# A change to a kernel

A Trainium2 kernel in raw Bass. Each change is traced through the code before it is run; then its result is given, and at the end why.

## The inputs

From the reference program:

~~~python
kernel_name = 'mk_conv_attn_hybrid_d2_conv_nchw512_r4_e61d72'
~~~

The reference program's inputs, by name, type and shape:

~~~text
x: float32 [32, 128, 32, 32]
L0_conv_norm_w: float32 [128]
L0_conv_norm_b: float32 [128]
L0_conv_qkv_w: float32 [384, 128]
L0_conv_qkv_b: float32 [384]
L0_conv_proj_w: float32 [128, 128]
L0_conv_proj_b: float32 [128]
L1_attn_wq_s: float32 [128, 128]
L1_attn_wk_s: float32 [128, 128]
L1_attn_wv_r: float32 [128, 32]
L1_attn_wq_r: float32 [128, 128]
L1_attn_wk_ret: float32 [16, 16]
L1_attn_w_out: float32 [128, 128]
L1_ffn_qidx: int32 [128, 128]
L1_ffn_scales: float32 [1024]
L1_ffn_W: float32 [128, 128]
~~~

## The kernel

This version passes the check below. Parts that the changes do not touch are left out, as marked.

~~~python
from contextlib import ExitStack
import numpy as np
import concourse.bass as bass
from concourse import mybir
F32 = mybir.dt.float32
F32R = mybir.dt.float32r
I32 = mybir.dt.int32
ALU = mybir.AluOpType
ACT = mybir.ActivationFunctionType
AXIS = mybir.AxisListType
P = 128
HALF = 512
HEADS = 8
HEAD_DIM = 16
RETRIEVERS = 2
PAIRS = HEADS // 2
GROUP = 4
QUAD = 32
GROUPS_L0 = 8
EPS = 1e-5
EXP_ARG_MAX = 80.0
NF4 = [-1.0, -0.6961928009986877, -0.5250730514526367, -0.39491748809814453, -0.28444138169288635,
       -0.18477343022823334, -0.09105003625154495, 0.0, 0.07958029955625534, 0.16093020141124725,
       0.24611230194568634, 0.33791524171829224, 0.44070982933044434, 0.5626170039176941,
       0.7229568362236023, 1.0]
NF4_BLOCK = 16
VECTOR_LINKS = 36
BANKS = 6
VECTOR_LOAD = {"turn_den": 0.4, "gate_arg": 2.2, "retrieve": 1.6, "out1": 3.5, "ffn": 2, "ln2_stats": 1.5,
               "ln1_stats": 1.5, "ln1_apply": 0.3, "ln2_apply": 0.3, "q0": 2.2, "k0": 2.2, "q1": 2, "k1": 2,
               "x_tokens": 2, "value0": 1.2, "max0": 2, "norm_stats": 2}
LAST_STEP_LOAD = 5
TENSOR_LOAD = {"den": 1.8, "turn_den": 0.9, "turn_u": 0.5, "rqk": 1.7, "mixed_channels": 0.9, "out1": 1.7, "ln2_channels": 0.9,
               "ffn": 1.7, "result": 0.9, "score0": 0.9, "value0": 1.75, "ln1_channels": 0.9, "q1": 1.7, "k1": 1.7,
               "rv": 1.7, "q0": 1.7, "k0": 1.7, "v0": 1.7, "max0": 0.45, "x_tokens": 0.9, "max_rows0": 0.9,
               "max_rows1": 0.45, "values": 0.95}
VALUES_AT = 0.3
SCORES_AT = 0.08
SCORES_SPREAD = 0.18
AHEAD = {"TAIL": -1, "HEAD": 0, "FRONT": 1, "NEXT": 2}
def banks_of(stage):
    return {
        "norm_group_mean": 1, "norm_group_var": 1, "q0": 2, "k0": 2, "v0": 2, "max0": 2, "max_rows0": 2,
        "score0": 1, "x_tokens": 2, "value0": 1, "ln1_channels": 2, "q1": 2, "k1": 2, "rv": 2,
        "scores": 1, "max1": 1, "max_rows1": 1, "rqk": 2, "den": 1, "mixed_channels": 2, "out1": 2,
        "ln2_channels": 2, "ffn": 2, "result": 2,
    }.get(stage, 0)
def schedule():
    steps = [[] for _ in range(32)]
    def put(step, image, stage, arg=0):
        steps[step].append((image, stage, arg))
    for phase in range(4):
        start = 8 * ((phase + 1) % 4)
        image = "HEAD" if phase < 3 else "TAIL"
        put(start + 1, image, "evict_u", phase)
        put(start + 1, image, "den", phase)
        turn = start + (2 if phase == 3 else 3)
        put(turn, image, "turn_den", phase)
        put(turn, image, "turn_u", phase)
        put(turn, image, "gate_arg", phase)
        put(turn + 1, image, "gate", phase)
        put(turn + 1, image, "retrieve", phase)
    put(1, "HEAD", "take_values")
    put(3, "HEAD", "rqk")
    put(4, "TAIL", "mixed_channels")
    put(5, "TAIL", "out1")
    put(5, "TAIL", "ln2_stats")
    for n in range(4):
        put(7 + n // 2, "TAIL", "ln2_apply", n)
        put(18, "FRONT", "ln1_apply", n)
    put(9, "TAIL", "ln2_channels")
    put(10, "TAIL", "ffn")
    put(12, "TAIL", "result")
    for n, step in enumerate((29, 30, 30, 31, 31, 0, 0, 1, 8, 9, 10, 11, 11, 12, 12, 13)):
        put(step, "NEXT" if step > 16 else "FRONT", "score0", n)
    for n, step in enumerate((2, 4, 6, 7, 13, 14, 15, 16)):
        put(step, "FRONT", "value0", n)
    put(16, "FRONT", "ln1_stats")
    put(19, "FRONT", "ln1_channels")
    put(20, "FRONT", "q1")
    put(21, "FRONT", "k1")
    put(23, "FRONT", "rv")
    put(15, "NEXT", "norm_stats")
    put(18, "NEXT", "norm_group_mean")
    put(19, "NEXT", "norm_group_var")
    put(20, "NEXT", "norm_apply")
    put(21, "NEXT", "q0")
    put(22, "NEXT", "k0")
    put(24, "NEXT", "v0")
    for n, step in enumerate((23, 23, 23, 24, 24, 25, 26, 26)):
        put(step, "NEXT", "max0", n)
    put(26, "NEXT", "x_tokens")
    put(28, "NEXT", "max_rows0")
    in_turn = []
    for phase in range(4):
        eight = range(8 * phase, 8 * phase + 8)
        ahead = (phase + 1) % 4
        image = "HEAD" if ahead else "FRONT"
        load = [sum(VECTOR_LOAD.get(stage, 0) for _, stage, _ in steps[step]) for step in eight]
        load[7] += LAST_STEP_LOAD
# ... lines 101 to 105 left out
        for n, step in enumerate(eight):
            maxima = [(image, "max1", (ahead, use)) for use in range(first, first + count[n])]
            first += count[n]
            early = [other for other in steps[step] if other[1] in ("gate", "evict_u", "take_values")]
            placed = [(0.0, one) for one in early]
            total = sum(TENSOR_LOAD.get(stage, 0) for _, stage, _ in steps[step]) or 1
            at = 0.0
            for one in steps[step]:
                if one[1] == "max_rows0":
                    placed.append((0.95, one))
                elif one[1] == "ln1_apply":
                    placed.append((0.1 + 0.22 * one[2], one))
                elif one[1] == "ln2_apply":
                    placed.append(((0.5, 0.65, 0.15, 0.35)[one[2]], one))
                elif one not in early:
                    placed.append((at / total, one))
                    at += TENSOR_LOAD.get(one[1], 0)
            behind = ("HEAD", "values", step - 1) if step else ("TAIL", "values", 31)
            placed.append((VALUES_AT if n else 0.02, behind))
# ... lines 125 to 132 left out
    def __init__(self):
        self.taken = 0
        self.looped = 0
    def take(self):
        bank, before = self.taken % BANKS, self.taken // BANKS + self.looped
        self.taken += 1
        return bank, before
    def skip(self, stage):
        self.taken += banks_of(stage)
class Links:
    def __init__(self, sem):
        self.sem = sem
        self.count = 0
        self.looped = 0
    def next(self):
        self.count += 1
        return self.count + self.looped
def wait(engine, sem, value):
    if not isinstance(value, int) or value > 0:
        engine.wait_ge(sem, value)
def in_order(engine, steps, images, stages, banks=None, links=None, first=None):
    def image_of(b, kinds):
        if first:
            first(b)
        for step in steps:
            for kind, stage, arg in step:
                if kind in kinds:
                    if stage in stages:
                        stages[stage](b + AHEAD[kind], arg)
                    elif banks:
                        banks.skip(stage)
    image_of(-2, ("NEXT",))
    image_of(-1, ("FRONT", "NEXT"))
    image_of(0, ("HEAD", "FRONT", "NEXT"))
    banks_per_image = sum(banks_of(stage) for step in steps for _, stage, _ in step)
    assert banks_per_image % BANKS == 0
    before = links.count if links else 0
    with engine.Fori(1, images - 2) as b:
        if banks:
            banks.looped = (b - 1) * (banks_per_image // BANKS)
        if links:
            links.looped = (b - 1) * VECTOR_LINKS
        image_of(b, tuple(AHEAD))
    if links:
        assert links.count - before == VECTOR_LINKS, links.count - before
        links.looped = (images - 4) * VECTOR_LINKS
    if banks:
        banks.looped = (images - 4) * (banks_per_image // BANKS)
    image_of(images - 2, ("HEAD", "TAIL", "FRONT"))
    image_of(images - 1, ("HEAD", "TAIL"))
    image_of(images, ("TAIL",))
def build(nc, x, norm_w, norm_b, qkv_w, qkv_b, proj_w, proj_b, wq_s, wk_s, wv_r, wq_r, wk_ret, w_out,
          qidx, scales, ffn_w, y):
    images, _, height, width = x.shape
    tokens = height * width
    tiles = tokens // P
    halves = tokens // HALF
    tiles_per_half = HALF // P
    scale0 = float(P) ** -0.5
    scale1 = float(HEAD_DIM) ** -0.5
    ring = 4
    phases = (HEADS // GROUP) * halves
    steps_per_image = phases * tiles
    adds = tiles - 2
    uses_per_phase = GROUP * tiles_per_half * halves
    stack_incs = 16 * 3 * 3 * (PAIRS // 2)
    x_dram = x.rearrange("b c h w -> b c (h w)")
    y_dram = y.rearrange("b c h w -> b c (h w)")
    with ExitStack() as ctx:
        def sb(name, shape, dtype=F32):
            return ctx.enter_context(nc.sbuf_tensor(name, shape, dtype))
        def psum(name, shape):
            return ctx.enter_context(nc.psum_tensor(name, shape, F32))
        def sem(name):
            return ctx.enter_context(nc.semaphore(name))
        ps_u = psum("ps_u", [P, HALF])
        ps_tok = psum("ps_tok", [P, HALF])
        ps_bank = psum("ps_bank", [P, BANKS, HALF])
        ident = sb("ident", [P, P])
        group_mean = sb("group_mean", [P, P])
        ones = sb("ones", [P, P])
        first_row = sb("first_row", [P, P], F32R)
        p0 = sb("p0", [P, tiles, HALF])
        setup_tiles = p0[:, :, :].rearrange("p a (b n) -> p (a b) n", n=P)
        qkv_rows = setup_tiles[:, 0:3, :]
        proj_rows, ffn_rows, wq_r_sb, wk_ret_blocks = (setup_tiles[:, n, :] for n in range(3, 7))
        bias_v, proj_bias, q_value, lora, lora_part = (setup_tiles[:, n, :] for n in range(7, 12))
        q_index = setup_tiles[:, 12, :].bitcast(I32)
# ... lines 221 to 228 left out
        wv_r_sb = sb("wv_r_sb", [P, RETRIEVERS * HEAD_DIM])
        wv_sb = sb("wv_sb", [P, 4, QUAD])
        w_out_sb = sb("w_out_sb", [P, P])
        norm_cols = sb("norm_cols", [P, 2])
# ... lines 233 to 262 left out
        rqk = sb("rqk", [P, tiles, P])
        p1 = sb("p1", [P, ring, GROUP, HALF])
        p_sum = sb("p_sum", [P, GROUP, HALF])
# ... lines 266 to 292 left out
        with nc.Block() as block:
            @block.sync
            def _(sp):
# ... lines 296 to 305 left out
                for to, source in loads:
                    sp.dma_start(to, source).then_inc(weights_loaded, 16)
                with nc.allow_non_contiguous_dma(reason="384 biases, once"):
                    sp.dma_start(qkv_bias[:, :], qkv_b.rearrange("(t o) -> o t", o=P)).then_inc(weights_loaded, 16)
# ... lines 310 to 316 left out
                def link(instruction):
                    instruction.then_inc(links.sem, 1)
                    pool.wait_ge(links.sem, links.next())
# ... lines 320 to 369 left out
                def link(instruction):
                    instruction.then_inc(links.sem, 1)
                    dve.wait_ge(links.sem, links.next())
# ... lines 373 to 399 left out
        def all_images():
# ... lines 401 to 411 left out
            value0_added = sem("value0_added")
            rqk_ready = sem("rqk_ready")
            den_inv_ready = sem("den_inv_ready")
            out1_added = sem("out1_added")
            dve_link = sem("dve_link")
            moments_ready = sem("moments_ready")
            spread_ready = sem("spread_ready")
            var_ready = [sem(f"var{n}_ready") for n in range(3)]
            rstd_ready = [sem(f"rstd{n}_ready") for n in range(3)]
            h_ready = sem("h_ready")
            hi_ready = [sem(f"hi{n}_ready") for n in range(2)]
            lo_ready = [sem(f"lo{n}_ready") for n in range(2)]
            v0_ready = sem("v0_ready")
            p0_ready = sem("p0_ready")
            x_used = sem("x_used")
            shift_ready = [sem(f"shift{n}_ready") for n in range(2)]
            normed_ready = [sem(f"normed{n}_ready") for n in range(2)]
            channels_ready = [sem(f"channels{n}_ready") for n in range(3)]
            rv_next_ready = sem("rv_next_ready")
            rv_ready = sem("rv_ready")
            p1_ready = sem("p1_ready")
            p1_summed = sem("p1_summed")
            values_done = sem("values_done")
            u_evicted = sem("u_evicted")
            p_sum_used = sem("p_sum_used")
            den_evicted = sem("den_evicted")
            gate_arg_ready = sem("gate_arg_ready")
            gate_exp_ready = sem("gate_exp_ready")
            mixed_ready = sem("mixed_ready")
            result_ready = sem("result_ready")
            out_ready = sem("out_ready")
            maxed = [sem(f"maxed{n}") for n in range(2)]
            max_ready = [sem(f"max{n}_ready") for n in range(2)]
            max_row_ready = [sem(f"max_row{n}_ready") for n in range(2)]
            stacked = [sem(f"stacked{n}") for n in range(2)]
            def sync_program(sp):
                def load(b):
                    wait(sp, x_used, halves * b)
                    sp.dma_start(x_sb[:, :], x_dram[bass.ds(b, 1), :, :].rearrange("b c n -> (b c) n"))\
                      .then_inc(x_loaded, 16)
                def stack(b, group):
                    sp.wait_ge(lo_ready[1], 2 * halves * (b + 1))
                    wait(sp, p1_ready, GROUP * (steps_per_image * (b - 1) + (group + 1) * steps_per_image // 2))
                    for pair in range(group * PAIRS // 2, (group + 1) * PAIRS // 2):
                        for part, (q_part, k_part) in enumerate(((q_hi, k_hi), (q_hi, k_lo), (q_lo, k_hi))):
                            sp.dma_start(q_stack[part * QUAD:(part + 1) * QUAD, pair, :].bitcast(F32),
                                         q_part[1][pair * QUAD:(pair + 1) * QUAD, :].bitcast(F32))\
                              .then_inc(stacked[group], 16)
                            for n in range(2):
                                at, row = pair * QUAD + n * HEAD_DIM, part * QUAD + n * HEAD_DIM
                                sp.dma_start(k_stack[row:row + HEAD_DIM, 2 * pair + n, :].bitcast(F32),
                                             k_part[1][at:at + HEAD_DIM, :].bitcast(F32))\
                                  .then_inc(stacked[group], 16)
                def store(b):
                    sp.wait_ge(out_ready, halves * (b + 1))
                    sp.dma_start(y_dram[bass.ds(b, 1), :, :].rearrange("b c n -> (b c) n"), out_sb[:, :])\
                      .then_inc(stored, 16)
                def hold(b):
                    sp.wait_ge(value0_added, tiles * (b + 1))
                    wait(sp, tokens_taken, 16 * b)
                    sp.dma_start(t_held[:, :, :], t_front[:, :, :]).then_inc(tokens_held, 16)
                def take(b):
                    sp.wait_ge(tokens_held, 16 * (b + 1))
                    wait(sp, out_ready, halves * b)
                    sp.dma_start(t_core[:, :, :], t_held[:, :, :]).then_inc(tokens_taken, 16)
                load(0)
# ... lines 478 to 501 left out
                take(images - 1)
                store(images - 1)
                sp.wait_ge(stored, 16 * (images + 1))
            def gpsimd_program(pool):
                def rstd0(b, arg):
                    pool.wait_ge(var_ready[0], b + 1)
                    pool.tensor_tensor(scale_shift0[:, 0:1], group0[:, 3:4], minus_half[:, 0:1], ALU.pow)\
                        .then_inc(rstd_ready[0], 1)
                def rstd_shift(n):
                    def stage(b, arg):
                        pool.wait_ge(var_ready[n + 1], b + 1)
                        pool.tensor_tensor(rstd1[:, n, :], var1[:, n, :], minus_half[:, 0:tiles], ALU.pow)\
                            .then_inc(rstd_ready[n + 1], 1)
                        pool.wait_ge(rstd_ready[n + 1], b + 1)
                        pool.tensor_tensor(shift1[:, n, :], mean1[:, n, :], rstd1[:, n, :], ALU.mult)\
                            .then_inc(shift_ready[n], 1)
                    return stage
                pool.memset(start_mark[:, :], 0.0).then_inc(stored, 16)
                def add_weights(b, step):
                    phase, key_tile = divmod(step, tiles)
                    if not 1 <= key_tile <= adds:
                        return
                    pool.wait_ge(p1_ready, GROUP * (steps_per_image * b + step + 1))
                    if key_tile == 1:
                        wait(pool, p_sum_used, phases * b + phase)
                    else:
                        pool.wait_ge(p1_summed, adds * (phases * b + phase) + key_tile - 1)
                    before = p1[:, (step - 1) % ring, :, :] if key_tile == 1 else p_sum[:, :, :]
                    pool.tensor_tensor(p_sum[:, :, :], before, p1[:, step % ring, :, :], ALU.add)\
                        .then_inc(p1_summed, 1)
                in_order(pool, steps, images, {"values": add_weights, "norm_group_var": rstd0,
                                               "ln1_stats": rstd_shift(0), "ln2_stats": rstd_shift(1)})
            def tensor_program(pe):
                banks = Banks()
                readers = []
                uses_before = []
                def open_bank(reader, value, *awaited):
                    bank, _ = banks.take()
                    if len(readers) >= BANKS and not any(readers[-BANKS][0] is sem for sem in awaited):
                        pe.wait_ge(*readers[-BANKS])
                    readers.append((reader, value))
                    return ps_bank[:, bank, :], bank_filled[bank]
                def first_of_image(b):
                    looped = not isinstance(b, int)
                    if looped or b == 0:
                        uses_before.append(len(readers))
                    if looped or b == images - 2:
                        image_0 = readers[slice(*uses_before)]
                        for reader, value in image_0[-BANKS:]:
                            each = sum(other is reader for other, _ in image_0)
                            readers.append((reader, value + (b - 1) * each))
                def group_mean_of(b, arg):
                    pe.wait_ge(moments_ready, b + 1)
                    out, filled = open_bank(spread_ready, 2 * (b + 1))
                    pe.matmul(out[:, 0:2], group_mean[:, :], moment0[:, :], start=True, stop=True)\
                      .then_inc(filled, 1)
                def group_var_of(b, arg):
                    pe.wait_ge(spread_ready, 2 * (b + 1))
                    out, filled = open_bank(var_ready[0], b + 1)
                    pe.matmul(out[:, 0:1], group_mean[:, :], spread0[:, :], start=True, stop=True)\
                      .then_inc(filled, 1)
                def project(weight, source, ready, count, reader, per_image, order):
                    def stage(b, arg):
                        pe.wait_ge(ready, count * (b + 1))
                        for half in range(halves):
                            out, filled = open_bank(reader, per_image * b + order + half + 1, ready)
                            pe.matmul(out, weight, source[:, half * HALF:(half + 1) * HALF],
                                      start=True, stop=True).then_inc(filled, 1)
                    return stage
                def project_tokens(weight, source, ready, count, reader):
                    def stage(b, arg):
                        pe.wait_ge(ready, count * (b + 1))
                        for half in range(halves):
                            out, filled = open_bank(reader, halves * b + half + 1, ready)
                            for i in range(tiles_per_half):
                                at = half * HALF + i * P
                                last = pe.matmul(out[:, i * P:(i + 1) * P], source[:, at:at + P], weight,
                                                 start=True, stop=True)
                            last.then_inc(filled, 1)
                    return stage
                def project_values(b, arg):
                    pe.wait_ge(channels_ready[0], halves * (b + 1))
                    for half in range(halves):
                        out, filled = open_bank(rv_next_ready, halves * b + half + 1, channels_ready[0])
                        for i in range(tiles_per_half):
                            at = (half * tiles_per_half + i) * P
                            last = pe.matmul(out[:, i * QUAD:i * QUAD + P], channels[:, at:at + P],
                                             wv_sb[:, :, :].rearrange("c a n -> c (a n)"), start=True, stop=True)
                        last.then_inc(filled, 1)
                def turn(source, ready, count, reader):
                    def stage(b, arg):
                        pe.wait_ge(ready, count * (b + 1))
                        for half in range(halves):
                            out, filled = open_bank(reader, halves * b + half + 1, ready)
                            for i in range(tiles_per_half):
                                last = pe.transpose(out[:, i * P:(i + 1) * P],
                                                    source[:, half * tiles_per_half + i, :], ident[:, :])
                            last.then_inc(filled, 1)
                    return stage
                def max0(b, i):
                    if i == 0:
                        pe.wait_ge(lo_ready[0], 2 * halves * (b + 1))
                    for half in range(halves):
                        out, filled = open_bank(maxed[0], halves * (tiles * b + i) + half + 1,
                                                *((lo_ready[0],) if i == 0 else ()))
                        pe.matmul(out, q_hi[0][:, i * P:(i + 1) * P], k_hi[0][:, half * HALF:(half + 1) * HALF],
                                  start=True, stop=True).then_inc(filled, 1)
                def max_rows0(b, arg):
                    pe.wait_ge(max_ready[0], b + 1)
                    for half in range(halves):
                        out, filled = open_bank(max_row_ready[0], halves * b + half + 1)
                        for i in range(tiles_per_half):
                            last = pe.transpose(out[0:QUAD, i * P:(i + 1) * P],
                                                max_cols0[:, half * tiles_per_half + i, :], ident[:, :])
                        last.then_inc(filled, 1)
                def score0(b, n):
                    half, key_tile = divmod(n, tiles)
                    if n == 0:
                        pe.wait_ge(max_row_ready[0], halves * (b + 1))
                    out, filled = open_bank(p0_ready, halves * tiles * b + n + 1, *((max_row_ready[0],) if n == 0 else ()))
                    keys, queries = slice(key_tile * P, (key_tile + 1) * P), slice(half * HALF, (half + 1) * HALF)
                    pe.matmul(out, k_hi[0][:, keys], q_hi[0][:, queries], start=True, stop=False)
                    pe.matmul(out, k_hi[0][:, keys], q_lo[0][:, queries], start=False, stop=False)
                    pe.matmul(out, first_row[:, :], max_row0[:, queries], start=False, stop=False)
                    pe.matmul(out, k_lo[0][:, keys], q_hi[0][:, queries], start=False, stop=True).then_inc(filled, 1)
                def value0(b, query_tile):
                    awaited = ()
                    if query_tile % tiles_per_half == 0:
# ... lines 630 to 632 left out
                        awaited = (v0_ready, p0_ready)
                    out, filled = open_bank(value0_added, tiles * b + query_tile + 1, *awaited)
                    at = query_tile % tiles_per_half * P
                    for key_tile in range(tiles):
                        last = pe.matmul(out[:, 0:P + 1], p0[:, key_tile, at:at + P], v0[:, key_tile, :],
                                         start=(key_tile == 0), stop=(key_tile == tiles - 1))
                    last.then_inc(filled, 1)
                def max1(b, arg):
                    phase, use = arg
                    group, q_half = divmod(phase, halves)
                    if use == 0:
                        pe.wait_ge(stacked[group], stack_incs * (b + 1))
                    i, n, half = use // (GROUP * halves), use // halves % GROUP, use % halves
                    head, at = group * GROUP + n, (q_half * tiles_per_half + i) * P
                    out, filled = open_bank(maxed[1], uses_per_phase * (phases * b + phase) + use + 1)
                    pe.matmul(out, q_stack[0:3 * QUAD, head // 2, at:at + P],
                              k_stack[0:3 * QUAD, head, half * HALF:(half + 1) * HALF],
                              start=True, stop=True).then_inc(filled, 1)
                def max_rows1(b, phase):
                    pe.wait_ge(max_ready[1], phases * b + phase + 1)
                    out, filled = open_bank(max_row_ready[1], phases * b + phase + 1)
                    for i in range(tiles_per_half):
                        last = pe.transpose(out[0:QUAD, i * P:(i + 1) * P], max_cols1[:, i, :], ident[:, :])
                    last.then_inc(filled, 1)
                def scores(b, arg):
                    step, n = arg
                    phase, key_tile = divmod(step, tiles)
                    group, half = divmod(phase, halves)
                    queries, keys = slice(half * HALF, (half + 1) * HALF), slice(key_tile * P, (key_tile + 1) * P)
                    awaited = ()
                    if key_tile == 0 and n == 0:
                        pe.wait_ge(max_row_ready[1], phases * b + phase + 1)
                        awaited = (max_row_ready[1],)
                    out, filled = open_bank(p1_ready, GROUP * (steps_per_image * b + step) + n + 1, *awaited)
                    head = GROUP * group + n
                    pe.matmul(out, k_stack[:, head, keys], q_stack[:, head // 2, queries], start=True, stop=True)\
                      .then_inc(filled, 1)
                def sum_values(b, step):
                    phase, key_tile = divmod(step, tiles)
                    if step == 0:
                        pe.wait_ge(rv_ready, b + 1)
                    if key_tile == 0:
                        wait(pe, u_evicted, phases * b + phase)
                    pe.wait_ge(p1_ready, GROUP * (steps_per_image * b + step + 1))
                    for n in range(GROUP):
                        last = pe.matmul(ps_u[n * QUAD:(n + 1) * QUAD, :], rv[:, key_tile, :],
                                         p1[:, step % ring, n, :], start=(key_tile == 0),
                                         stop=(key_tile == tiles - 1))
                    last.then_inc(values_done, 1)
                def den(b, phase):
                    pe.wait_ge(p1_summed, adds * (phases * b + phase + 1))
                    out, filled = open_bank(den_evicted, phases * b + phase + 1)
                    last_weights = p1[:, (phase * tiles + tiles - 1) % ring, :, :]
                    for source in (p_sum, last_weights):
                        for n in range(GROUP):
                            last = pe.matmul(out[n * QUAD:(n + 1) * QUAD, :], ones[:, 0:QUAD], source[:, n, :],
                                             start=(source is p_sum), stop=(source is last_weights))
                        last.then_inc(p_sum_used if source is p_sum else filled, 1)
                def turn_den(b, phase):
                    pe.wait_ge(den_evicted, phases * b + phase + 1)
                    wait(pe, mixed_ready, phases * b + phase)
                    for i in range(tiles_per_half):
                        last = pe.transpose(ps_tok[:, i * P:(i + 1) * P], den_sb[:, i * P:(i + 1) * P], ident[:, :])
                    last.then_inc(turned_den, 1)
                def turn_u(b, phase):
                    pe.wait_ge(u_evicted, phases * b + phase + 1)
                    pe.wait_ge(den_inv_ready, phases * b + phase + 1)
                    for i in range(tiles_per_half):
                        last = pe.transpose(ps_tok[:, i * P:(i + 1) * P], u_sb[:, i * P:(i + 1) * P], ident[:, :])
                    last.then_inc(turned_u, 1)
                stages = {
                    "norm_group_mean": group_mean_of, "norm_group_var": group_var_of,
                    "q0": project(qk_w[:, 0, :], work, h_ready, 1, lo_ready[0], 2 * halves, 0),
                    "k0": project(qk_w[:, 1, :], work, h_ready, 1, lo_ready[0], 2 * halves, halves),
                    "v0": project_tokens(value_w[:, :], work, h_ready, 1, v0_ready),
                    "max0": max0, "max_rows0": max_rows0, "score0": score0,
                    "x_tokens": turn(x_sb[:, :].rearrange("c (i n) -> c i n", n=P), x_loaded, 16, x_used),
                    "value0": value0,
                    "ln1_channels": turn(work_tok, normed_ready[0], 4, channels_ready[0]),
                    "q1": project(wq_sb[:, :], channels, channels_ready[0], halves, lo_ready[1], 2 * halves, 0),
                    "k1": project(wk_sb[:, :], channels, channels_ready[0], halves, lo_ready[1], 2 * halves, halves),
                    "rv": project_values,
                    "max1": max1, "max_rows1": max_rows1,
                    "rqk": project_tokens(gate_w[:, :], channels, channels_ready[0], halves, rqk_ready),
                    "scores": scores, "values": sum_values, "den": den, "turn_den": turn_den, "turn_u": turn_u,
                    "mixed_channels": turn(mixed, mixed_ready, phases, channels_ready[1]),
                    "out1": project_tokens(w_out_sb[:, :], channels, channels_ready[1], halves, out1_added),
                    "ln2_channels": turn(work_tok, normed_ready[1], 4, channels_ready[2]),
                    "ffn": project_tokens(ffn_w_sb[:, :], channels, channels_ready[2], halves, result_ready),
                    "result": turn(t_core, result_ready, halves, out_ready),
                }
                in_order(pe, steps, images, stages, banks, first=first_of_image)
            def scalar_program(act):
                banks = Banks()
                def read_bank():
                    bank, before = banks.take()
                    act.wait_ge(bank_filled[bank], before + 1)
                    return ps_bank[:, bank, :]
                def halves_to(of_half, ready):
                    def stage(b, arg):
                        for half in range(halves):
                            bank = read_bank()
                            to, columns = of_half(half)
                            act.copy(to, columns(bank)).then_inc(ready, 1)
                    return stage
                def norm_group_mean(b, arg):
                    bank = read_bank()
                    act.activation(spread0[:, :], bank[:, 0:1], ACT.Square, scale=float(2 * halves), bias=minus_sum0[:, :])\
                       .then_inc(spread_ready, 1)
                    act.copy(group0[:, 0:1], bank[:, 0:1]).then_inc(group_read, 1)
                    act.activation(group0[:, 1:2], bank[:, 1:2], ACT.Identity, bias=eps_col[:, :])\
                       .then_inc(spread_ready, 1)
                def norm_group_var(b, arg):
                    bank = read_bank()
                    act.wait_ge(spread_ready, 2 * (b + 1))
                    act.activation(group0[:, 3:4], bank[:, 0:1], ACT.Identity, scale=1.0 / (2 * halves) ** 2,
                                   bias=group0[:, 1:2])\
                       .then_inc(var_ready[0], 1)
# ... lines 751 to 764 left out
                def upper_part(to, layer):
                    def stage(b, arg):
                        if layer:
                            for group in range(2):
                                wait(act, stacked[group], stack_incs * b)
                        for half in range(halves):
                            bank = read_bank()
                            at = slice(half * HALF, (half + 1) * HALF)
                            bias = 0.0 if layer else qkv_bias[:, (0 if to is q_hi[0] else 1):(1 if to is q_hi[0] else 2)]
                            act.activation(to[:, at], bank, ACT.Identity, bias=bias)\
                               .then_inc(hi_ready[layer], 1)
                    return stage
                def v0_part(half):
                    return (v0[:, half * tiles_per_half:(half + 1) * tiles_per_half, 0:P],
                            lambda bank: bank.rearrange("p (i c) -> p i c", c=P))
                def channels_part(half):
                    return channels[:, half * HALF:(half + 1) * HALF], lambda bank: bank
                def rv_values(b, arg):
                    for half in range(halves):
                        columns = read_bank()[:, 0:tiles_per_half * QUAD].rearrange("p (i n) -> p i n", n=QUAD)
                        act.copy(rv_next[:, half * tiles_per_half:(half + 1) * tiles_per_half, :], columns)\
                           .then_inc(rv_next_ready, 1)
                def score0(b, n):
                    if n % tiles == 0:
                        wait(act, value0_added, tiles_per_half * (halves * b + n // tiles))
                    act.activation(p0[:, n % tiles, :], read_bank(), ACT.Exp, scale=scale0).then_inc(p0_ready, 1)
                def max_rows0(b, arg):
                    for half in range(halves):
                        act.copy(max_row0[0:QUAD, half * HALF:(half + 1) * HALF], read_bank()[0:QUAD, :])\
                           .then_inc(max_row_ready[0], 1)
                def max_rows1(b, phase):
                    group, half = divmod(phase, halves)
                    pairs = slice(group * GROUP // 2, (group + 1) * GROUP // 2)
                    act.copy(q_stack[3 * QUAD:, pairs, half * HALF:(half + 1) * HALF],
                             read_bank()[0:QUAD, :].unsqueeze(1).broadcast_to([QUAD, GROUP // 2, HALF]))\
                       .then_inc(max_row_ready[1], 1)
                def rqk_part(half):
                    return (rqk[:, half * tiles_per_half:(half + 1) * tiles_per_half, :],
                            lambda bank: bank.rearrange("p (i c) -> p i c", c=P))
                def normalise(n, source):
                    def stage(b, part):
                        if part == 0:
                            act.wait_ge(shift_ready[n], b + 1)
                        for i in range(part * tiles // 4, (part + 1) * tiles // 4):
                            last = act.activation(work_tok[:, i, :], source[:, i, :], ACT.Identity,
                                                  scale=rstd1[:, n, i:i + 1], bias=shift1[:, n, i:i + 1])
                        last.then_inc(normed_ready[n], 1)
                    return stage
                def take_values(b, arg):
                    act.wait_ge(rv_next_ready, halves * (b + 1))
                    wait(act, values_done, steps_per_image * b)
                    act.copy(rv[:, :, :], rv_next[:, :, :]).then_inc(rv_ready, 1)
                def weights(b, arg):
                    step, n = arg
                    done = steps_per_image * b + step
                    if n == 0:
                        wait(act, values_done, done - ring + 1)
                        phase, key_tile = divmod(step - ring, tiles)
                        if key_tile <= adds:
                            wait(act, p1_summed, adds * (phases * b + phase) + max(key_tile, 1))
                        else:
                            wait(act, den_evicted, phases * b + phase + 1)
                    act.activation(p1[:, step % ring, n, :], read_bank(), ACT.Exp, scale=scale1)\
                       .then_inc(p1_ready, 1)
                def evict_u(b, phase):
                    act.wait_ge(values_done, tiles * (phases * b + phase + 1))
                    act.copy(u_sb[:, :], ps_u[:, :]).then_inc(u_evicted, 1)
                def den(b, phase):
                    act.copy(den_sb[:, :], read_bank()).then_inc(den_evicted, 1)
                def gate(b, phase):
                    act.wait_ge(gate_arg_ready, phases * b + phase + 1)
                    act.activation(gate_exp[:, :, 0], gate_top[:, :], ACT.Exp, scale=-scale1)\
                       .then_inc(gate_exp_ready, 1)
                def result(b, arg):
                    act.wait_ge(stored, 16 * (b + 1))
                    for half in range(halves):
                        bank = read_bank()
                        act.copy(out_sb[:, half * HALF:(half + 1) * HALF], bank)\
                           .then_inc(out_ready, 1)
                stages = {
                    "norm_group_mean": norm_group_mean, "norm_group_var": norm_group_var, "norm_apply": norm_apply,
                    "q0": upper_part(q_hi[0], 0), "k0": upper_part(k_hi[0], 0),
                    "v0": halves_to(v0_part, v0_ready), "score0": score0,
                    "ln1_channels": halves_to(channels_part, channels_ready[0]),
                    "q1": upper_part(q_hi[1], 1), "k1": upper_part(k_hi[1], 1),
                    "rv": rv_values,
                    "max_rows0": max_rows0, "max_rows1": max_rows1, "take_values": take_values,
                    "ln1_apply": normalise(0, t_front), "ln2_apply": normalise(1, t_core),
                    "rqk": halves_to(rqk_part, rqk_ready), "den": den,
                    "scores": weights, "evict_u": evict_u, "gate": gate,
                    "mixed_channels": halves_to(channels_part, channels_ready[1]),
                    "ln2_channels": halves_to(channels_part, channels_ready[2]), "result": result,
                }
                in_order(act, steps, images, stages, banks)
            def vector_program(dve):
                banks, links = Banks(), Links(dve_link)
                def link(instruction):
                    instruction.then_inc(links.sem, 1)
                    dve.wait_ge(links.sem, links.next())
                def read_bank():
                    bank, before = banks.take()
                    dve.wait_ge(bank_filled[bank], before + 1)
                    return ps_bank[:, bank, :]
                def norm_stats(b, arg):
                    dve.wait_ge(x_loaded, 16 * (b + 1))
                    for half in range(halves):
                        dve.bn_stats(stat0[:, half, :], x_sb[:, half * HALF:(half + 1) * HALF])\
                           .then_inc(moment_link, 1)
                    dve.wait_ge(moment_link, halves * (b + 1))
                    dve.tensor_reduce(minus_sum0[:, :], stat0[:, :, 1:6:3], AXIS.XY, ALU.add, negate=True)
                    dve.bn_aggr(moment0[:, :], stat0[:, :, :]).then_inc(moments_ready, 1)
                def lower_part(hi, lo, layer):
# ... lines 877 to 891 left out
                def max0(b, i):
                    for half in range(halves):
                        dve.tensor_reduce(max_part0[:, i, half:half + 1], read_bank(), AXIS.X, ALU.max)\
                           .then_inc(maxed[0], 1)
                    if i == tiles - 1:
                        dve.wait_ge(maxed[0], halves * tiles * (b + 1))
                        dve.tensor_reduce(max_cols0[:, :, 0], max_part0[:, :, :], AXIS.X, ALU.max, negate=True)\
                           .then_inc(max_ready[0], 1)
                def max1(b, arg):
                    phase, use = arg
                    i, n, half = use // (GROUP * halves), use // halves % GROUP, use % halves
                    dve.tensor_reduce(max_part1[:, i, n, half:half + 1], read_bank(), AXIS.X, ALU.max)\
                       .then_inc(maxed[1], 1)
                    if use == uses_per_phase - 1:
                        dve.wait_ge(maxed[1], uses_per_phase * (phases * b + phase + 1))
                        dve.tensor_reduce(max_cols1[:, :, 0:GROUP], max_part1[:, :, :, :], AXIS.X, ALU.max,
                                          negate=True).then_inc(max_ready[1], 1)
                def x_tokens(b, arg):
                    wait(dve, tokens_held, 16 * b)
                    for half in range(halves):
                        bank = read_bank()
                        at = slice(half * tiles_per_half, (half + 1) * tiles_per_half)
                        dve.tensor_tensor(t_front[:, at, :], bank.rearrange("p (i c) -> p i c", c=P),
                                          token_bias[:, :].unsqueeze(1).broadcast_to([P, tiles_per_half, P]),
                                          ALU.add).then_inc(x_used, 1)
# ... lines 917 to 930 left out
                def layer_norm_stats(n):
                    def stage(b, arg):
                        for i in range(tiles):
                            last = dve.bn_aggr(moment1[:, n, i, 0:2], stat1[:, n, i, :].rearrange("p (a c) -> p a c", a=1))
                        link(last)
                        dve.tensor_reduce(mean1[:, n, :], moment1[:, n, :, 0:1], AXIS.X, ALU.add, negate=True)
                        dve.tensor_reduce(var1[:, n, :], moment1[:, n, :, 1:3], AXIS.X, ALU.add)\
                           .then_inc(var_ready[n + 1], 1)
                    return stage
                def turn_den(b, phase):
                    dve.wait_ge(turned_den, phases * b + phase + 1)
                    den_rows = ps_tok[:, :].rearrange("p (m r) -> p m r", r=QUAD)[:, :, 0]
                    dve.reciprocal(den_inv[:, :], den_rows).then_inc(den_inv_ready, 1)
                u_rows = ps_tok[:, :].rearrange("p (m r) -> p m r", r=QUAD)
                wide = [P, tiles_per_half * GROUP, HEAD_DIM]
                def gate_arg(b, phase):
                    group, half = divmod(phase, halves)
                    if phase == 0:
                        dve.wait_ge(rqk_ready, halves * (b + 1))
                    dve.wait_ge(den_inv_ready, phases * b + phase + 1)
                    dve.wait_ge(turned_u, phases * b + phase + 1)
                    link(dve.tensor_tensor(u_rows, u_rows, den_inv[:, :].unsqueeze(2).broadcast_to(
                        [P, tiles_per_half * GROUP, QUAD]), ALU.mult))
# ... lines 954 to 958 left out
                    link(dve.tensor_reduce(gate_sum[:, :, 0], prod[:, 0, :, :], AXIS.X, ALU.add))
                    dve.tensor_reduce(gate_top[:, :], gate_sum[:, :, :], AXIS.X, ALU.max).then_inc(gate_arg_ready, 1)
                def retrieve(b, phase):
                    group, half = divmod(phase, halves)
                    dve.wait_ge(gate_exp_ready, phases * b + phase + 1)
                    link(dve.tensor_reduce(gate_den[:, :], gate_exp[:, :, :], AXIS.X, ALU.add))
                    link(dve.reciprocal(gate_part[:, :], gate_den[:, :]))
                    link(dve.tensor_tensor(prod[:, 1, :, :], u_rows[:, :, HEAD_DIM:],
                                           gate_part[:, :].unsqueeze(2).broadcast_to(wide), ALU.mult))
                    if phase == 0:
                        wait(dve, channels_ready[1], halves * b)
                    to = mixed[:, half * tiles_per_half:(half + 1) * tiles_per_half,
                               group * GROUP * HEAD_DIM:(group + 1) * GROUP * HEAD_DIM]
# ... lines 972 to 1006 left out
                def _(sp):
                    sync_program(sp)
                @block.gpsimd
                def _(pool):
                    gpsimd_program(pool)
                @block.tensor
                def _(pe):
                    tensor_program(pe)
                @block.scalar
                def _(act):
                    scalar_program(act)
                @block.vector
                def _(dve):
                    vector_program(dve)
        all_images()
_INS = ["x", "L0_conv_norm_w", "L0_conv_norm_b", "L0_conv_qkv_w", "L0_conv_qkv_b", "L0_conv_proj_w",
        "L0_conv_proj_b", "L1_attn_wq_s", "L1_attn_wk_s", "L1_attn_wv_r", "L1_attn_wq_r", "L1_attn_wk_ret",
        "L1_attn_w_out", "L1_ffn_qidx", "L1_ffn_scales", "L1_ffn_W"]
def kernel(**inputs):
# ... lines 1026 to 1029 left out
    for name in _INS:
        a = np.ascontiguousarray(inputs[name])
        arrays[f"in_{name}"] = a
        args.append(nc.dram_tensor(f"in_{name}", a.shape, mybir.dt.from_np(a.dtype), kind="ExternalInput").ap())
    shape = inputs["x"].shape
    args.append(nc.dram_tensor("out_y", shape, F32, kind="ExternalOutput").ap())
    build(nc, *args)
    result = run_bass_kernel_spmd(nc, [arrays], core_ids=[0])
    return result.results[0]["out_y"]
~~~

## The check

Each version is built for the chip and then run in the instruction-level simulator with its race detector on. The run must end, and the outputs must be finite and agree with the reference within bounds. A version can fail by a data race, a semaphore race, a deadlock, NaN or inf, wrong values, a read of memory that it has not written, or a refusal by the build. The simulator fills memory that was never written with NaN and refuses most reads of bytes that still belong to an earlier tile. The race detector takes semaphore waits and drains, with what follows from them, as order. Queue order serves between TensorE's matmuls and transposes, except in the row-tile case below; on another engine it does not order a compute instruction's write after an earlier compute instruction's read, whatever the distance. It also counts as data races, when nothing orders them, two engines on one PSUM bank and 32-partition quadrant, reads included; two matmuls from different row tiles of one tiling mode into one bank and quadrant; and two Pool instructions in which different Q7 cores both read or both write the same 16 partitions, the cores being counted from each operand's start partition. A wait on an engine's compute instruction covers its earlier compute instructions. Most reads of SBUF or PSUM bytes last written under another tensor's name are refused, padding included.

## Change 1, to the kernel above

~~~diff
--- before.py
+++ after.py
@@ -30,7 +30,7 @@
                "ln1_stats": 1.5, "ln1_apply": 0.3, "ln2_apply": 0.3, "q0": 2.2, "k0": 2.2, "q1": 2, "k1": 2,
                "x_tokens": 2, "value0": 1.2, "max0": 2, "norm_stats": 2}
 LAST_STEP_LOAD = 5
-TENSOR_LOAD = {"den": 1.8, "turn_den": 0.9, "turn_u": 0.5, "rqk": 1.7, "mixed_channels": 0.9, "out1": 1.7, "ln2_channels": 0.9,
+TENSOR_LOAD = {"den": 0.9, "turn_den": 0.9, "turn_u": 0.5, "rqk": 1.7, "mixed_channels": 0.9, "out1": 1.7, "ln2_channels": 0.9,
                "ffn": 1.7, "result": 0.9, "score0": 0.9, "value0": 1.75, "ln1_channels": 0.9, "q1": 1.7, "k1": 1.7,
                "rv": 1.7, "q0": 1.7, "k0": 1.7, "v0": 1.7, "max0": 0.45, "x_tokens": 0.9, "max_rows0": 0.9,
                "max_rows1": 0.45, "values": 0.95}
@@ -53,8 +53,8 @@
         start = 8 * ((phase + 1) % 4)
         image = "HEAD" if phase < 3 else "TAIL"
         put(start + 1, image, "evict_u", phase)
-        put(start + 1, image, "den", phase)
-        turn = start + (2 if phase == 3 else 3)
+        put(start + 2, image, "den", phase)
+        turn = start + (3 if phase == 3 else 4)
         put(turn, image, "turn_den", phase)
         put(turn, image, "turn_u", phase)
         put(turn, image, "gate_arg", phase)
@@ -62,15 +62,15 @@
         put(turn + 1, image, "retrieve", phase)
     put(1, "HEAD", "take_values")
     put(3, "HEAD", "rqk")
-    put(4, "TAIL", "mixed_channels")
-    put(5, "TAIL", "out1")
-    put(5, "TAIL", "ln2_stats")
+    put(5, "TAIL", "mixed_channels")
+    put(6, "TAIL", "out1")
+    put(7, "TAIL", "ln2_stats")
     for n in range(4):
-        put(7 + n // 2, "TAIL", "ln2_apply", n)
+        put(8 + n // 2, "TAIL", "ln2_apply", n)
         put(18, "FRONT", "ln1_apply", n)
-    put(9, "TAIL", "ln2_channels")
-    put(10, "TAIL", "ffn")
-    put(12, "TAIL", "result")
+    put(10, "TAIL", "ln2_channels")
+    put(11, "TAIL", "ffn")
+    put(13, "TAIL", "result")
     for n, step in enumerate((29, 30, 30, 31, 31, 0, 0, 1, 8, 9, 10, 11, 11, 12, 12, 13)):
         put(step, "NEXT" if step > 16 else "FRONT", "score0", n)
     for n, step in enumerate((2, 4, 6, 7, 13, 14, 15, 16)):
@@ -193,7 +193,7 @@
     ring = 4
     phases = (HEADS // GROUP) * halves
     steps_per_image = phases * tiles
-    adds = tiles - 2
+    adds = tiles - 1
     uses_per_phase = GROUP * tiles_per_half * halves
     stack_incs = 16 * 3 * 3 * (PAIRS // 2)
     x_dram = x.rearrange("b c h w -> b c (h w)")
@@ -433,7 +433,6 @@
             p1_summed = sem("p1_summed")
             values_done = sem("values_done")
             u_evicted = sem("u_evicted")
-            p_sum_used = sem("p_sum_used")
             den_evicted = sem("den_evicted")
             gate_arg_ready = sem("gate_arg_ready")
             gate_exp_ready = sem("gate_exp_ready")
@@ -523,7 +522,7 @@
                         return
                     pool.wait_ge(p1_ready, GROUP * (steps_per_image * b + step + 1))
                     if key_tile == 1:
-                        wait(pool, p_sum_used, phases * b + phase)
+                        wait(pool, den_evicted, phases * b + phase)
                     else:
                         pool.wait_ge(p1_summed, adds * (phases * b + phase) + key_tile - 1)
                     before = p1[:, (step - 1) % ring, :, :] if key_tile == 1 else p_sum[:, :, :]
@@ -682,12 +681,10 @@
                 def den(b, phase):
                     pe.wait_ge(p1_summed, adds * (phases * b + phase + 1))
                     out, filled = open_bank(den_evicted, phases * b + phase + 1)
-                    last_weights = p1[:, (phase * tiles + tiles - 1) % ring, :, :]
-                    for source in (p_sum, last_weights):
-                        for n in range(GROUP):
-                            last = pe.matmul(out[n * QUAD:(n + 1) * QUAD, :], ones[:, 0:QUAD], source[:, n, :],
-                                             start=(source is p_sum), stop=(source is last_weights))
-                        last.then_inc(p_sum_used if source is p_sum else filled, 1)
+                    for n in range(GROUP):
+                        last = pe.matmul(out[n * QUAD:(n + 1) * QUAD, :], ones[:, 0:QUAD], p_sum[:, n, :],
+                                         start=True, stop=True)
+                    last.then_inc(filled, 1)
                 def turn_den(b, phase):
                     pe.wait_ge(den_evicted, phases * b + phase + 1)
                     wait(pe, mixed_ready, phases * b + phase)
@@ -820,10 +817,7 @@
                     if n == 0:
                         wait(act, values_done, done - ring + 1)
                         phase, key_tile = divmod(step - ring, tiles)
-                        if key_tile <= adds:
-                            wait(act, p1_summed, adds * (phases * b + phase) + max(key_tile, 1))
-                        else:
-                            wait(act, den_evicted, phases * b + phase + 1)
+                        wait(act, p1_summed, adds * (phases * b + phase) + max(key_tile, 1))
                     act.activation(p1[:, step % ring, n, :], read_bank(), ACT.Exp, scale=scale1)\
                        .then_inc(p1_ready, 1)
                 def evict_u(b, phase):
~~~

### Trace

1. The diff, hunk by hunk.
   - `TENSOR_LOAD["den"]` goes from 1.8 to 0.9. It only moves fractional places inside a step.
   - `den` moves from `start + 1` to `start + 2`. `turn_den`, `turn_u`, `gate_arg` move to `start + 4` (phase 3: step 3), and `gate` and `retrieve` follow at `turn + 1`.
   - The TAIL stages `mixed_channels`, `out1`, `ln2_stats`, `ln2_apply`, `ln2_channels`, `ffn`, `result` move to 5, 6, 7, 8–9, 10, 11, 13.
   - `adds` goes from `tiles - 2` to `tiles - 1`.
   - The semaphore `p_sum_used` is dropped.
   - Pool's first add waits on `den_evicted`.
   - `den` on TensorE reads only `p_sum`, in four matmuls, start and stop both True.
   - `weights` on ScalarE always waits on `p1_summed`.

2. Counts. The groups hold 4 heads, and the 32 lists in `schedule` with 16 `score0` entries over two halves fit tiles = 8, halves = 2, phases = 4. `adds` becomes 7. Pool adds at key_tile 1..7: key_tile 1 reads p1 slots 0 and 1, and key_tile 7 reads slot 7 % 4 = 3. Seven increments a phase match `adds * (phases * b + phase + 1)`: 7 for the first phase, 14 for the second, 28 at image end. All eight key tiles are in `p_sum`, so one pass over `p_sum` gives the whole denominator.

3. Is p_sum overwritten before `den` has read it? Key_tile 1 of phase 1 waits for `den_evicted` 1. ScalarE increments that after `read_bank()`, which waits for `filled` on the fourth matmul. The Trainium skill states that matmuls complete in program order, so the earlier three are covered. The write is ordered by `wait(pool, den_evicted, phases * b + phase)`.

4. Is a p1 slot rewritten early? For step 4, `divmod(0, 8)` gives key_tile 0 and a wait for 1, the add that reads slots 0 and 1. For step 11, step - ring = 7 and the wait is for 7, the add of key tile 7. For step 0 of a later image, `divmod(-4, 8)` is (-1, 4), so the wait is 7·(4b − 1) + 4, the previous image's last phase. `values_done` covers TensorE's reads, and `den` no longer reads p1. Closed by `wait(act, p1_summed, ...)`.

5. Can the new waits form a cycle? Weights of step start+4 need the add of key_tile 1, which needs `den` of the phase before, now at `start + 2`. Formerly weights of `start + 3` needed `den_evicted`, with `den` at `start + 1`. The distance is two steps both times. The scores' exact placement is in a left-out part of `schedule`. `den` is put first for its step, so its fraction is 0. No cycle shows.

6. `den` output: four outputs at PSUM partitions 0, 32, 64, 96 are different column tiles. Each start clears only its own bank × quadrant according to the Trainium skill, and the contraction spans all 128 rows, so no row tile differs. Legal. The bank count of `den` stays 1.

7. The moved turn stages: which buffers do they share with stages that did not move? `rqk` stays at `put(3, "HEAD", "rqk")`. ScalarE writes the single buffer `rqk` there through `halves_to(rqk_part, rqk_ready)`, for image b. `gate_arg` of phase 3 is a TAIL stage, on image b − 1, and is the last use of that image's `rqk`: `gate_arg` waits `rqk_ready` only at phase 0, so all four phases use that one fill. Its reading line lies in the left-out part of `gate_arg`, but the `rqk_ready` wait has no other purpose among the printed lines.

8. What ordered write after read before the change? For phase 3, start = 0: `gate_arg` at step 2 and `gate` at step 3. `gate` is in `early` and is placed at 0.0, so ScalarE ran `act.wait_ge(gate_arg_ready, phases * b + phase + 1)` in step 3 ahead of its `rqk` copy. That wait follows the last instruction of VectorE's `gate_arg`, and so covers the read of `rqk`.

9. Now turn = 3 for phase 3, and `gate` is at step 4. At b = 1, ScalarE runs `rqk` of image 1 in step 3 and only in step 4 waits for `gate_arg_ready` 4 of image 0. `halves_to` itself waits only for `bank_filled`. Does another path order it?

10. TensorE's side: `rqk` waits `channels_ready[0]`, ScalarE's fill by `ln1_channels`. `open_bank` waits for the reader six banks back. Step 3's listed loads are `turn_den` 0.9, `turn_u` 0.5, `rqk` 1.7, total 3.1, so `gate_arg` (load 0 on TensorE) and `rqk` stand at the same fraction, 1.4 / 3.1 = 0.45. Every bank opened before `rqk` belongs to a stage listed no later than `gate_arg`. A `maxed` value awaited there is therefore an increment VectorE issues before `gate_arg`, and cannot prove that `gate_arg` has finished. `turn_u` comes before both and only releases `gate_arg`. `turn_den`'s `mixed_ready` wait is for phase 2's retrieve, which is also earlier.

11. Could ScalarE get order from its own queue in step 3? Its other entries are `weights`, awaiting banks, `values_done` and `p1_summed`, none of which comes from VectorE's `gate_arg`. No printed wait closes the pair. After `turn_u`, VectorE first multiplies `u_rows` and links, then reaches its `rqk` product, while TensorE goes on to the `rqk` matmuls and ScalarE to their copy. Phase 3 has half 1, and ScalarE's second copy rewrites tiles 4–7 of `rqk`.

12. Remaining places. `mixed_channels` at 5 follows `retrieve` phase 3 at 4. TensorE's `rqk` reads `channels` at step 3, before the fill at 5. `work_tok` is written at 8–9 and 18, with `ln2_channels` at 10 between. `result` at 13 precedes `ln1_apply`. Sync's placement of `take` is partly left out in `sync_program`, but its waits are on counts.

13. Weighing. The sum, the ring and the bank counts hold. The one fault is ScalarE's write of `rqk` for image b against VectorE's phase 3 `gate_arg` read for image b − 1, since the wait that separated them moved one step behind the write. The missing order holds on any timing and is first met at image 1. If the timing also let the write win, values would be wrong, but the race detector should report first. The forecast is a data race in SBUF.

Verdict before the run: it fails with a data race (chance of passing: 7 in 100).

### Result

The version failed with a data race.

~~~text
RaceCondition: Single-core race (core 0)
WRITE(rqk) without proper synchronization with prior op READ(rqk) which is DVE instruction #402, but this WRITE is only synchronized with DVE instructions through #398.
Prior Instruction I-9432 : DVE TensorTensor wait:S[dve_link]>=R[DVE_tmp_9429] out=[dt.float32@prod_set:[[512, 128], [1, 256]]] in=[dt.float32@ps_tok_set+16:[[512, 128], [32, 16], [1, 16]], dt.float32@rqk_set+576:[[1024, 128], [128, 4], [1, 64]]] op=AluOpType.mult  update:S[dve_link]++1
Current Instruction I-7128 : ACT TensorCopy wait:S[bank5_filled]>=R[Activation_tmp_7119] out=[dt.float32@rqk_set+512:[[1024, 128], [1, 512]]] in=[dt.float32@ps_bank_set+2560:[[3072, 128], [1, 512]]]  update:S[rqk_ready]++1
~~~

## Trying a fix

Steps 8 to 11 found this. READ(rqk) is VectorE's #402, the rqk product, while ACT's I-7128 is ordered only through #398. Its output at rqk_set+512 is half 1, overlapping the input at rqk_set+576. Moving `rqk` to step 4 puts its copy behind `gate`'s wait again.

~~~diff
--- before.py
+++ after.py
@@ -62,5 +62,5 @@
         put(turn + 1, image, "retrieve", phase)
     put(1, "HEAD", "take_values")
-    put(3, "HEAD", "rqk")
+    put(4, "HEAD", "rqk")
     put(5, "TAIL", "mixed_channels")
     put(6, "TAIL", "out1")
~~~

In step 4 `gate` of phase 3 is early, so ScalarE waits for `gate_arg_ready` before both `rqk` copies, as it did one step earlier in the passing kernel. TensorE still reads `channels` before `mixed_channels` at step 5, and phase 0's `gate_arg` comes at step 12. The bank total stays, and `rqk` has no vector load. What remains is a shifted bank order and any fault in left-out lines that this race hid. Chance of passing: 86 in 100.

The patched version passed the check.

The pass confirms that `rqk` at step 4 is ordered behind `gate`, with every other part of the change kept. It cures the fault and adds no wait. The copy stands one step after phase 3's `gate_arg`, as in the first kernel. A `gate_arg_ready` wait in ScalarE's `rqk` stage is another possible place to mend, which was not run. By the printed lines `gate` and `rqk` both get the fraction 0.0 in step 4. That `gate` goes first among equals rests on left-out lines, and the pass is the evidence for it. The patched version was not run on a chip.

## Why change 1 failed

The deciding rule is that engines are ordered only through semaphores; the Trainium skill calls unsynchronized access to the same memory a real hazard. `bank_filled` covers the source bank, not VectorE's earlier read of the destination.

In the first kernel `turn` was 2 for phase 3 and `gate` sat in step 3, where `early` places it at 0.0. `rqk` gets 0.0 there too, and the lines that order equal places are left out. The first kernel's pass supports that `gate` came ahead of the copy.

A chip has the same missing order; whether a given run would read wrong values was not run.

The trace in hindsight. Steps 7 to 9 decided it, and they hold. Step 11 singled out the half-1 copy, which is the one reported.

Step 10's account of banks opened before `rqk`, and step 11's list of ScalarE's entries in step 3, rested on left-out placement lines in `schedule`; the reported race shows that no such path ordered the read. Step 7 inferred the `rqk` read from a left-out line of `gate_arg`; the message prints it.

The "first met at image 1" of step 13 agrees with register-valued waits in both instructions, but the message prints no image number. The `p_sum`, ring and bank closures are supported by the patched version's pass.

To carry over. When stages move in a software-pipelined schedule, check each single buffer that a compute instruction refills for the next image: the refill must stay behind a wait or an explicit drain, on the writing engine, that covers the old image's last read, directly or through other engines' waits. Here that wait belonged to another stage, `gate`, which moved away.
